# A change to a kernel

A Trainium2 kernel in raw Bass. Each change is traced through the code before it is run; then its result is given, and at the end why.

## The inputs

From the reference program:

~~~python
kernel_name = 'mk_flamingo_gated_d1_seqx_r8_4a3878'
~~~

The reference program's inputs, by name, type and shape:

~~~text
x: float32 [16, 128, 128]
ctx_1024: float32 [16, 128, 128]
g_xattn: float32 [1]
g_ffn: float32 [1]
L0_xattn_Wq: float32 [128, 128]
L0_xattn_bq: float32 [128]
L0_xattn_Wk: float32 [128, 128]
L0_xattn_bk: float32 [128]
L0_xattn_Wv: float32 [128, 128]
L0_xattn_bv: float32 [128]
L0_xattn_Wo: float32 [128, 128]
L0_xattn_bo: float32 [128]
L0_ffn_gate_w: float32 [128, 8]
L0_ffn_gate_b: float32 [8]
L0_ffn_w1: float32 [8, 128, 512]
L0_ffn_b1: float32 [8, 512]
L0_ffn_w2: float32 [8, 512, 128]
L0_ffn_b2: float32 [8, 128]
~~~

## The kernel

This version passes the check below. Parts that the changes do not touch are left out, as marked.

~~~python
import numpy as np
import concourse.bass as bass
from concourse import mybir
from contextlib import ExitStack
SEQS, QLEN, D = 16, 128, 128
HEADS, HD = 16, 8
EXPERTS, HID = 8, 512
TOKENS = SEQS * QLEN
P = 128
CHUNK = 4
CT = CHUNK * QLEN
CHUNKS = SEQS // CHUNK
# ... lines 13 to 20 left out
VZ = 2 * VW
# ... lines 22 to 24 left out
XW = D + EXPERTS
RW = 144
SCALE_AT, SHIFT_AT, TOKEN_AT = XW, XW + 1, XW + 2
WROW = HID + HC * D + HC
WARM = 10
EPS = 1e-5
GROUP = CHUNK
# ... lines 32 to 34 left out
FIRST_PACK = (("wk", D), ("bk", 1), ("wq", D), ("bq", 1), ("ident", P), ("bv", 1))
VALUE_PACK = (("wv", D),)
LATE_PACK = (("wo", D), ("wog", EXPERTS), ("gate_w", EXPERTS), ("centre", P), ("wo_rows", D), ("bo_col", 1),
# ... lines 38 to 40 left out
ROW_PACK = (("bo", D), ("bog", EXPERTS), ("gate_b", EXPERTS), ("gates", 2))
TERM_PARTS = {"q": (0, 1, 2, 0, 1, 0), "k": (0, 0, 0, 1, 1, 2)}
def build(nc, io):
# ... lines 44 to 48 left out
    with ExitStack() as ctx:
        def sb(name, shape, dt=fp32):
            return ctx.enter_context(nc.sbuf_tensor(name, shape, dt))
        def sem(name):
            return ctx.enter_context(nc.semaphore(name))
# ... lines 54 to 62 left out
        wk, bk, wq, bq, ident, bv = (field("first", FIRST_PACK, n) for n, _ in FIRST_PACK)
        wv = field("value", VALUE_PACK, "wv")
        wox = field("late", LATE_PACK, "wo", XW)
        (_, wog, gate_w, centre, wo_rows, bo_col, expert_no, region, upto, tiles_no, token_no, row_no, spare) = (
            field("late", LATE_PACK, n) for n, _ in LATE_PACK)
        upto = upto.rearrange("p (e f) -> p e f", e=EXPERTS)
        identb, before = (field("half", HALF_PACK, n) for n, _ in HALF_PACK)
        box = field("row", ROW_PACK, "bo", XW)
# ... lines 71 to 76 stand in the diff
        x = sb("x", [P, SEQS, XW])
        routed = sb("routed", [P, SEQS, RW])
        ctxT = sb("ctxT", [P, TOKENS])
        stats = sb("stats", [P, SEQS, 6])
        mv = sb("mv", [P, SEQS, 2])
        veps, shift, rstd, power, std = (sb(n, [P, SEQS]) for n in ("veps", "shift", "rstd", "power", "std"))
        stats2 = sb("stats2", [P, SEQS, 6])
        mv2 = sb("mv2", [P, SEQS, 2])
        veps2, rstd2 = sb("veps2", [P, SEQS]), sb("rstd2", [P, SEQS])
        xn = [sb(f"xn{u}", [P, CHUNK, D]) for u in range(RING)]
# ... lines 87 to 95 left out
        probs = [sb(f"probs{u}", [P, HALVES, 2, CHUNK, P]) for u in range(2)]
# ... lines 97 to 99 left out
        headsT = sb("headsT", [P, P])
# ... lines 101 to 119 left out
        R, LOADS = 6, 12
# ... lines 121 to 130 left out
        scaled = [take(D, "q") for u in range(R)]
        rowsT = [take(P, "q") for u in range(R)]
        hidT = [take(HC * P, "k").rearrange("p (c t) -> p c t", c=HC) for u in range(R)]
        result = [take(D, "k") for t in range(TILES)]
        pairs = [ctx.enter_context(nc.psum_tensor(f"pair{i}", [P, 2 * CT], fp32)) for i in range(3)]
        act_bank, dve_bank = (ctx.enter_context(nc.psum_tensor(f"bank{i}", [P, CT], fp32)) for i in (6, 7))
        bank = [pair[:, k * CT:(k + 1) * CT] for pair in pairs for k in range(2)]
# ... lines 138 to 142 left out
        projected = dve_bank[:, 256:256 + XW]
        gate_x = dve_bank[:, 392:392 + CHUNK * EXPERTS]
        ranks = dve_bank[:, 424:424 + (GROUP + 1) * EXPERTS].rearrange("p (t e) -> p t e", e=EXPERTS)
        s_first, s_wv, s_row, s_half, s_late, s_b2 = (
            sem(f"{n}_loaded") for n in ("first_pack", "value_pack", "row_pack", "half_pack", "late_pack", "b2_rows"))
        s_xin = [sem(f"x_{c}_loaded") for c in range(CHUNKS)]
        s_cin = [sem(f"ctx_{c}_loaded") for c in range(CHUNKS)]
        s_slots = [sem(f"other_slots_{c}_filled") for c in range(CHUNKS)]
        s_clear = {n: sem(f"{n}_stack_cleared") for n in "kq"}
        s_ones, s_vzero, s_azero = sem("ones_ready"), sem("v_columns_ready"), sem("act_bank_cleared")
        s_gates, s_spare = sem("gates_ready"), sem("spare_stored")
        s_veps, s_rstd, s_shift1 = sem("variance_plus_eps_ready"), sem("rstd_ready"), sem("row_shift_and_std_ready")
        s_xn = {e: sem(f"xn_ready_by_{e}") for e in ("act", "dve", "pool")}
        s_xt, s_xtc = sem("xn_transposed"), sem("xnT_ready")
        s_proj, s_high, s_rest, s_mid, s_low = (
            {n: sem(f"{n}_{what}") for n in "kq"} for what in ("projected", "high_ready", "rest_ready", "middle_ready", "low_ready"))
        s_stack = {n: [sem(f"{n}_stack_{c}_filled") for c in range(CHUNKS)] for n in "kq"}
# ... lines 160 to 166 stand in the diff
        s_s2, s_exp, s_pv, s_ot, s_ott = (sem(n) for n in (
            "shifted_halves_ready", "probs_halves_ready", "pv_done", "pv_evacuated", "pv_transposed"))
        s_rs, s_norm, s_ht, s_htc, s_wo, s_x1 = (sem(n) for n in (
            "sums_inverted", "heads_normalised", "heads_transposed", "headsT_ready", "output_projected", "x1_ready"))
        s_st2, s_ag2, s_veps2, s_rstd2 = (sem(n) for n in ("x1_stats_ready", "x1_moments_ready", "x1_veps_ready", "x1_rstd_ready"))
        s_shift, s_gexp, s_oh, s_rank, s_routed = (sem(n) for n in (
            "gate_logits_shifted", "gate_exp_ready", "choice_ready", "ranks_ready", "row_places_ready"))
        s_scat, s_scat_last = sem("first_rows_scattered"), sem("last_rows_scattered")
        s_base = sem("next_group_bases_ready")
        s_token = sem("tokens_found")
        s_again = sem("rows_read_again_marked")
        s_taba, s_tabb = sem("early_table_ready"), sem("late_table_ready")
        s_tile = [sem(f"tile_loaded_{u}") for u in range(LOADS)]
        s_out = sem("results_stored")
        s_wexp, s_b2g, s_w1 = sem("expert_weights_loaded"), sem("b2_gated"), sem("w1_in_place")
        s_z, s_tt, s_ttc, s_up, s_ra, s_rv, s_down, s_xb2, s_res = (sem(n) for n in (
            "rows_scaled", "rows_transposed", "rowsT_ready", "hidden_ready", "relu_by_act", "relu_by_dve",
            "expert_out_ready", "rows_with_b2_ready", "result_ready"))
        class Order:
            def __init__(self, eng, s):
                self.eng, self.sem, self.n, self.at = eng, s, 0, {}
            def after(self, ins):
                self.mark(ins, None)
                self.eng.wait_ge(self.sem, self.n)
            def mark(self, ins, what):
                self.n += 1
                ins.then_inc(self.sem, 1)
                self.at[what] = self.n
            def need(self, what):
                self.eng.wait_ge(self.sem, self.at[what])
        def wait(eng, s, value):
            if value > 0:
                eng.wait_ge(s, value)
        def chunk(c):
            return slice(c * CHUNK, (c + 1) * CHUNK)
        def tok(u):
            return slice(u * QLEN, (u + 1) * QLEN)
        def seq_of(n):
            return n // CHUNK, tok(n % CHUNK)
        ALL_STACK = 16 * TERMS
        LAG_MT, LAG_S2, LAG_PV, LAG_HT = 1, 3, 4, 5
        ACT_ROWS = 2
        FRONT_K, FRONT_Q, FRONT_G = {2: 2, 6: 3}, {3: 2, 7: 3}, {4: 2, 8: 3}
        ROUTE, PLACE = {9: 0, 13: 1}, {11: 0}
        def items(n):
            return [n - lag if 0 <= n - lag < SEQS else None for lag in (0, LAG_MT, LAG_S2, LAG_PV, LAG_HT)]
# ... lines 213 to 233 left out
        late_turned, late_projected = bank[2 * spare_pair], bank[2 * spare_pair + 1][:, 0:XW]
# ... lines 235 to 245 left out
        def group(g):
            return slice(g * GROUP, (g + 1) * GROUP)
        def out_place(t):
            if t < EARLY - 1:
                return bank[6][:, t * D:(t + 1) * D]
            return bank[5 + (t - EARLY + 1) % 2][:, 0:D]
        block = ctx.enter_context(nc.Block())
        @block.sync
        def _(sp):
            def load_x(c):
                sp.dma_start(x[:, chunk(c), 0:D], io["x"][:, chunk(c), :]).then_inc(s_xin[c], 16)
# ... lines 257 to 289 left out
            def padding():
                sp.dma_start(b2g[:, :, :].rearrange("p e d -> p (e d)"), io["b2"].to_broadcast([P, EXPERTS * D])).then_inc(s_b2, 16)
# ... lines 292 to 307 left out
            def load_tile(t):
                first = sp.value_load(tab[0:1, TILES + t:TILES + t + 1], min_val=0, max_val=EXPERTS * CAP)
                wait(sp, s_z, t - LOADS + 1)
# ... lines 311 to 322 left out
        def _(pool):
            order = Order(pool, s_pool)
            G = nc.gpsimd
            order.after(G.memset(power[:, :], -0.5))
            G.memset(kst[:, 0].rearrange("p g t -> p (g t)").bitcast(fp32), 0.0).then_inc(s_clear["k"], 1)
            G.memset(vall[:, :, :, VW:VZ + VW], 0.0)
            G.memset(vall[:, :, :, VZ + VW + HD:2 * VZ], 1.0)
            G.memset(vall[:, :, :, HD:VW], 1.0).then_inc(s_vzero, 1)
            def powers(c):
                pool.wait_ge(s_veps, c + 1)
                G.tensor_tensor(rstd[:, chunk(c)], veps[:, chunk(c)], power[:, chunk(c)], ALU.pow).then_inc(s_rstd, 1)
                pool.wait_ge(s_rstd, c + 1)
                order.after(G.tensor_tensor(shift[:, chunk(c)], mv[:, chunk(c), 0], rstd[:, chunk(c)], ALU.mult))
                order.after(G.tensor_scalar(shift[:, chunk(c)], shift[:, chunk(c)], -1.0, 0.0, ALU.mult, ALU.add))
                G.tensor_tensor(std[:, chunk(c)], veps[:, chunk(c)], rstd[:, chunk(c)], ALU.mult).then_inc(s_shift1, 1)
            def normalise(c):
                wait(pool, s_xt, c - RING + 1)
                for b in range(CHUNK):
                    at = c * CHUNK + b
                    ins = G.tensor_scalar(xn[c % RING][:, b, :], x[:, at, 0:D], rstd[:, at:at + 1], shift[:, at:at + 1],
                                          ALU.mult, ALU.add)
                ins.then_inc(s_xn["pool"], 1)
            def lower_parts(n, c):
                pool.wait_ge(s_rest[n], c + 1)
                if c >= RING:
                    pool.wait_ge(s_stack[n][c - RING], ALL_STACK)
                order.after(G.tensor_copy(part[n][c % RING][:, 1, :], rest[n][c % RING][:, :]))
                G.tensor_tensor(part[n][c % RING][:, 2, :], rest[n][c % RING][:, :], part[n][c % RING][:, 1, :], ALU.subtract)\
                 .then_inc(s_low[n], 1)
            def add_bias(c):
# ... lines 353 to 358 stand in the diff
                 .then_inc(s_xb, 1)
            def powers2(g, of=None):
                of = of or group(g)
                pool.wait_ge(s_veps2, g + 1)
                G.tensor_tensor(rstd2[:, of], veps2[:, of], power[:, of], ALU.pow).then_inc(s_rstd2, 1)
            def scatter(seqs):
                for t in seqs:
                    pool.wait_ge(s_routed, t // GROUP + 1)
                    pool.indirect_dma_start(rows_dram, bass.IndirectOffsetOnAxis(ap=rowpos[:, t:t + 1], axis=0),
                                            routed[:, t, :], None).then_inc(s_scat if t < SEQS - GROUP else s_scat_last, 16)
            def split_max(n):
                pool.wait_ge(s_mx, HALVES * (n + 1))
                wait(pool, s_mt, n - 1)
                order.after(G.tensor_copy(nmax[n % 2][:, :, 0, :], smax[n % 2][:, :, :]))
                G.tensor_tensor(nmax[n % 2][:, :, 1, :], smax[n % 2][:, :, :], nmax[n % 2][:, :, 0, :], ALU.subtract)\
                 .then_inc(s_nm, 1)
            def gate_b2():
                pool.wait_ge(s_b2, 16)
                G.tensor_scalar(b2g[:, :, :].rearrange("p e d -> p (e d)"), b2g[:, :, :].rearrange("p e d -> p (e d)"),
                                gates[:, 1:2], 0.0, ALU.mult, ALU.add).then_inc(s_b2g, 1)
# ... lines 379 to 424 left out
            def find_tokens(t):
# ... lines 426 to 428 left out
                G.tensor_tensor(token[:, t:t + 1], rows[t][:, TOKEN_AT:TOKEN_AT + 1].bitcast(i32), again[:, t:t + 1], ALU.add)\
# ... lines 430 to 439 left out
        def _(act):
            A = nc.scalar.activation
# ... lines 442 to 444 left out
            A(junk[:, :], onesb[:, 0:1], ACT.Exp)
# ... lines 446 to 450 left out
            def high(n, c):
# ... lines 452 to 454 left out
                A(part[n][c % RING][:, 0, :], front_bank(n, c), ACT.Identity, bias=bk if n == "k" else bq)\
                    .then_inc(s_high[n], 1)
            def middle(n):
                act.wait_ge(s_rest[n], 1)
                A(part[n][0][:, 1, :], rest[n][0][:, :], ACT.Copy).then_inc(s_mid[n], 1)
            def turn_out(c):
                act.wait_ge(s_xt, c + 1)
                wait(act, s_xg, c - RING + 1)
                A(xnT[c % RING][:, :], turned_bank(c), ACT.Copy).then_inc(s_xtc, 1)
            def values(c):
                act.wait_ge(s_v, c + 1)
                for r in range(2):
                    at = r * (VZ + VW)
                    ins = A(vall[:, chunk(c), :, at:at + HD].rearrange("p b j d -> p (b j) d"),
                            value_bank(c).rearrange("p (m r d) -> p m r d", r=2, d=HD)[:, :, r, :], ACT.Copy)
# ... lines 470 to 473 left out
            A(xn[0][:, 3, :], x[:, 3, 0:D], ACT.Identity, bias=shift[:, 3:4], scale=rstd[:, 3:4]).then_inc(s_xn["act"], 1)
# ... lines 475 to 482 left out
            A(gates[:, :], gate_in, ACT.Tanh).then_inc(s_gates, 1)
# ... lines 484 to 488 left out
            A(act_bank[:, :].rearrange("p (k d) -> p k d", d=P), spare[:, 0:P].unsqueeze(1).to_broadcast([P, CHUNK, P]), ACT.Copy)\
                .then_inc(s_azero, 1)
            def exponent(s, t):
                if t == 0:
                    wait(act, s_pv, s - 1)
                act.wait_ge(s_s2, HALVES * s + t + 1)
                A(probs[s % 2][:, t].rearrange("p h g q -> p (h g q)"), pairs[home["shifted", s, t]][:, :], ACT.Exp,
                  scale=HD ** -0.5).then_inc(s_exp, 1)
            def gate_exp(g):
                act.wait_ge(s_shift, g + 1)
                A(escore[:, group(g), :], shifted[:, group(g), :], ACT.Exp).then_inc(s_gexp, 1)
            def copy_max(m, turned=max_turned):
                wait(act, s_mrow[m % 4], 16 * (m // 4))
                if m >= 2:
                    act.wait_ge(s_mrow[(m - 2) % 4], 16 * ((m - 2) // 4 + 1))
                A(nmaxT[m % 2][:, :], turned, ACT.Copy).then_inc(s_mtc, 1)
            def copy_sums(v, out=pv_out):
# ... lines 506 to 513 stand in the diff
                    exponent(s, 0)
                if v is not None:
                    act.wait_ge(s_pv, v + 1)
                if m is not None:
                    act.wait_ge(s_mt, m + 1)
                if h is not None:
                    act.wait_ge(s_ht, h + 1)
                if v is not None:
                    copy_sums(v)
                if h is not None:
# ... lines 524 to 529 stand in the diff
                    act.dma_start(qst[6:P:32, c, :, u], nmaxT[m % 2][:, :]).then_inc(s_mrow[m % 4], 16)
                if n - 1 in ROUTE:
                    gate_exp(ROUTE[n - 1])
                if s is not None:
                    exponent(s, 1)
                if n in FRONT_K:
                    high("k", FRONT_K[n])
                    turn_out(FRONT_K[n])
                if n in FRONT_Q:
                    high("q", FRONT_Q[n])
                    values(FRONT_Q[n])
            exponent(13, 0)
            act.wait_ge(s_ht, 12)
# ... lines 543 to 551 stand in the diff
            act.wait_ge(s_ht, 13)
            copy_heads(12, late_heads)
# ... lines 554 to 559 stand in the diff
            act.wait_ge(s_ht, 14)
# ... lines 561 to 570 stand in the diff
            def scale_rows(t):
                act.wait_ge(s_tile[t % LOADS], 16 * (t // LOADS + 1))
                wait(act, s_tt, t - R + 1)
                A(scaled[t % R], rows[t][:, 0:D], ACT.Identity, bias=rows[t][:, SHIFT_AT:SHIFT_AT + 1],
                  scale=rows[t][:, SCALE_AT:SCALE_AT + 1]).then_inc(s_z, 1)
            def turn_rows(t):
                act.wait_ge(s_tt, t + 1)
                wait(act, s_up, t - R + 1)
                A(rowsT[t % R], bank[0][:, 0:P], ACT.Copy).then_inc(s_ttc, 1)
            def relu(t):
                act.wait_ge(s_up, t + 1)
                wait(act, s_down, t - R + 1)
                for c in range(HC if t < EARLY else HC - 1):
                    ins = A(hidT[t % R][:, c, :], bank[1 + t % 2][:, c * P:(c + 1) * P], ACT.Relu,
                            bias=w1cur[t % R][:, HID + c:HID + c + 1])
# ... lines 586 to 603 left out
        def _(dve):
            order = Order(dve, s_chain)
# ... lines 606 to 613 left out
            V.memset(routed[:, :, SCALE_AT:RW], 0.0)
            def first_stats(c):
                dve.wait_ge(s_xin[c], 16)
                for b in range(c * CHUNK, (c + 1) * CHUNK):
                    ins = V.bn_stats(stats[:, b, :], x[:, b, 0:D])
                order.after(ins)
                for b in range(c * CHUNK, (c + 1) * CHUNK):
                    ins = V.bn_aggr(mv[:, b, :], stats[:, b, :])
                order.after(ins)
                V.tensor_scalar(veps[:, chunk(c)], mv[:, chunk(c), 1], EPS, None, ALU.add).then_inc(s_veps, 1)
            def take_rest(n, c):
                dve.wait_ge(s_high[n], c + 1)
                wait(dve, s_low[n], c - RING + 1)
                V.scalar_tensor_tensor(out=rest[n][c % RING][:, :], in0=front_bank(n, c), scalar=bk if n == "k" else bq,
                                       in1=part[n][c % RING][:, 0, :], op0=ALU.add, op1=ALU.subtract).then_inc(s_rest[n], 1)
# ... lines 629 to 631 left out
            def x_gate(c, where):
                V.tensor_tensor(x[:, chunk(c), D:XW], where.rearrange("p (t e) -> p t e", e=EXPERTS),
                                std[:, chunk(c)].unsqueeze(2).to_broadcast([P, CHUNK, EXPERTS]), ALU.mult).then_inc(s_xg, 1)
            first_stats(0)
            dve.wait_ge(s_rstd, 1)
            for b in range(CHUNK - 1):
                ins = V.tensor_scalar(xn[0][:, b, :], x[:, b, 0:D], mv[:, b, 0:1], rstd[:, b:b + 1], ALU.subtract, ALU.mult)
# ... lines 639 to 649 left out
            V.tensor_copy(routed[:, :, TOKEN_AT].bitcast(i32), token_no.bitcast(i32))
            first_stats(3)
            take_rest("q", 1)
            def first_gates():
# ... lines 654 to 660 left out
                dve.wait_ge(s_gates, 1)
            turned = pv_turned.rearrange("p (j w) -> p j w", w=32)[:, :, 0:VZ].rearrange("p j (r d) -> p j r d", r=2)
            def maxima(q, t):
                if t == 0:
                    wait(dve, s_nm, q - 1)
                dve.wait_ge(s_s1, HALVES * q + t + 1)
# ... lines 667 to 675 stand in the diff
            def second_veps(g, of=None):
                of = of or group(g)
                dve.wait_ge(s_ag2, of.stop)
                V.tensor_scalar(veps2[:, of], mv2[:, of, 1], EPS, None, ALU.add).then_inc(s_veps2, 1)
            GE = [P, GROUP, EXPERTS]
            def wide(a):
                return a.unsqueeze(2).to_broadcast(GE)
# ... lines 683 to 690 stand in the diff
                order.need("logit")
                order.mark(V.tensor_tensor(logit[:, of, :], logit[:, of, :], all_rows(gate_b), ALU.add), "logit")
            def sort_logits(g):
                order.need("logit")
                for t in range(g * GROUP, (g + 1) * GROUP):
                    ins = V.max(top[:, t, :], logit[:, t, :])
                order.mark(ins, "top")
            def shift_logits(g):
                of = group(g)
# ... lines 700 to 707 left out
            def take_best(g):
                of = group(g)
                order.need("found")
                order.mark(V.tensor_copy(best2[:, of, :], found[:, of, 0:2]), "best")
            def how_far_apart(g):
                of = group(g)
                order.need("best")
                order.mark(V.tensor_tensor(apart[:, of], best2[:, of, 1], best2[:, of, 0], ALU.subtract), "apart")
            def take_lead(g):
                of = group(g)
                dve.wait_ge(s_gexp, g + 1)
                order.need("apart")
                order.mark(V.scalar_tensor_tensor(out=lead[:, of], in0=escore[:, of, 1], scalar=0.0, in1=apart[:, of],
                                                  op0=ALU.is_gt, op1=ALU.mult), "lead")
            def pick_later(g):
                of = group(g)
                order.need("lead")
                order.mark(V.scalar_tensor_tensor(out=pickno[:, of], in0=lead[:, of], scalar=0.0, in1=best2[:, of, 0],
                                                  op0=ALU.max, op1=ALU.add), "pick")
            def mark_choice(g):
                order.need("pick")
                V.tensor_tensor(chosenb[g][:, 0:GROUP, :], all_rows(expert_no), wide(pickno[:, group(g)]), ALU.is_equal)\
                 .then_inc(s_oh, 1)
            def sum_scores(g):
                of = group(g)
                V.reduce_sum(esum[:, of], escore[:, of, :], axis=AX.X)
                V.scalar_tensor_tensor(out=w_a[:, of], in0=lead[:, of], scalar=0.0, in1=escore[:, of, 1],
                                       op0=ALU.is_gt, op1=ALU.mult)
                order.mark(V.scalar_tensor_tensor(out=w_b[:, of], in0=lead[:, of], scalar=0.0, in1=escore[:, of, 0],
                                                  op0=ALU.is_le, op1=ALU.mult), "sums")
            def invert_sums(g):
                of = group(g)
                order.need("sums")
                V.reciprocal(erec[:, of], esum[:, of])
                order.mark(V.tensor_tensor(weight[:, of], w_a[:, of], w_b[:, of], ALU.add), "weight")
            def weigh_rows(g):
                of = group(g)
                order.need("weight")
                order.mark(V.tensor_tensor(weight[:, of], weight[:, of], erec[:, of], ALU.mult), "weight")
            def scale_rows(g):
                of = group(g)
                order.need("weight")
                order.mark(V.tensor_tensor(routed[:, of, SCALE_AT], weight[:, of], rstd2[:, of], ALU.mult), "scale")
            def shift_rows(g):
                of = group(g)
                order.need("scale")
                V.scalar_tensor_tensor(out=routed[:, of, SHIFT_AT], in0=mv2[:, of, 0], scalar=-1.0, in1=routed[:, of, SCALE_AT],
# ... lines 755 to 760 stand in the diff
                order.mark(ins, "logit")
                order.need("logit")
                for t in seqs:
                    ins = V.max(top[:, t, :], logit[:, t, :])
                order.mark(ins, "top")
                order.need("top")
                of = slice(seqs[0], seqs[-1] + 1)
                ins = V.tensor_tensor(shifted[:, of, :], top[:, of, :], top[:, of, 0:1].to_broadcast([P, len(seqs), EXPERTS]),
                                      ALU.subtract)
                if seqs[-1] == SEQS - 1:
                    ins.then_inc(s_shift, 1)
                for t in seqs:
# ... lines 773 to 785 left out
            def add_bases(g, ranks=ranks):
                of = group(g)
                order.mark(V.tensor_tensor(hit[:, of, :], ranks[:, 0:GROUP, :], all_rows(base(g)), ALU.add), "hit")
                V.tensor_tensor(base(g + 1), ranks[:, GROUP, :], base(g), ALU.add).then_inc(s_base, 1)
            def keep_chosen(g):
                of = group(g)
                order.need("hit")
                order.mark(V.tensor_tensor(hit[:, of, :], hit[:, of, :], chosenb[g][:, 0:GROUP, :], ALU.mult), "hit")
            def sum_places(g):
                of = group(g)
                order.need("hit")
                order.mark(V.reduce_sum(place[:, of], hit[:, of, :], axis=AX.X), "place")
            def round_places(g):
                of = group(g)
# ... lines 800 to 807 left out
            def past_ends(tiles, of_each):
                shape = [P, tiles, EXPERTS]
                order.after(V.tensor_tensor(tab8[:, :, :], upto, of_each.unsqueeze(1).to_broadcast(E88), ALU.mult))
# ... lines 811 to 814 left out
                if tiles == LATE:
                    V.tensor_tensor(past_limit[:, :, :], past[:, :, :], limit_step[:, :].unsqueeze(1).to_broadcast(shape), ALU.mult)
                order.after(V.tensor_tensor(past[:, 0:tiles, :], past[:, 0:tiles, :],
                                            adjust[:, :].unsqueeze(1).to_broadcast(shape), ALU.mult))
                order.after(V.reduce_sum(tile_r[:, 0:tiles], past[:, 0:tiles, :], axis=AX.X))
            def count_rows():
                dve.wait_ge(s_base, GROUPS - 1)
# ... lines 822 to 828 left out
            def adjust_starts():
                order.need("full")
                order.mark(V.tensor_scalar(adjust[:, :], full[:, :], -float(P), float(CAP), ALU.mult, ALU.add), "adjust")
            def spread_full():
                order.mark(V.tensor_tensor(tab8[:, :, :], upto, full[:, :].unsqueeze(1).to_broadcast(E88), ALU.mult), "ends")
# ... lines 834 to 844 left out
            def step_past():
                order.need("tile_e")
                order.need("adjust")
                order.mark(V.tensor_tensor(past[:, 0:EARLY, :], past[:, 0:EARLY, :],
                                           adjust[:, :].unsqueeze(1).to_broadcast(early_shape), ALU.mult), "past")
                order.mark(V.tensor_scalar(tile_at[:, 0:EARLY], tiles_no[:, 0:EARLY], float(P), float(P), ALU.mult, ALU.add), "tile_at")
# ... lines 851 to 855 left out
            def write_starts():
# ... lines 857 to 859 left out
                V.tensor_tensor(tab[:, TILES:TILES + EARLY], tile_at[0:1, 0:EARLY], tile_r[0:1, 0:EARLY], ALU.add).then_inc(s_taba, 1)
            def early_done():
                order.after(V.tensor_tensor(behind[:, :], full[:, :], ends[:, :], ALU.subtract))
                order.after(V.tensor_scalar(behind[:, :], behind[:, :], float(EARLY), 0.0, ALU.add, ALU.max))
                order.after(V.tensor_tensor(done[:, 0:EXPERTS], behind[:, :], full[:, :], ALU.min))
                order.after(V.tensor_tensor(behind[:, :], done[:, 1:EXPERTS + 1], done[:, 0:EXPERTS], ALU.subtract))
                V.tensor_scalar(first_at[:, :], done[:, 0:1], float(P), float(P), ALU.mult, ALU.add)
            def late_table():
                dve.wait_ge(s_base, GROUPS)
                V.tensor_tensor(limit_step[:, :], limit[:, 1:EXPERTS + 1], limit[:, 0:EXPERTS], ALU.subtract)
                order.after(V.scalar_tensor_tensor(out=count_i[:, :], in0=limit[:, 0:EXPERTS], scalar=float(P - 1), in1=region,
                                                   op0=ALU.add, op1=ALU.subtract))
# ... lines 872 to 875 left out
                order.after(V.tensor_scalar(adjust[:, :], adjust[:, :], float(P), float(CAP), ALU.mult, ALU.add))
                past_ends(LATE, left[:, :])
                order.after(V.tensor_scalar(tile_at[:, :], tiles_no[:, 0:LATE], float(P), first_at[:, 0:1], ALU.mult, ALU.add))
                order.after(V.tensor_tensor(tile_r[:, :], tile_at[:, :], tile_r[:, :], ALU.add))
                order.after(V.reduce_sum(tile_end[:, :], past_limit[:, :, :], axis=AX.X))
                order.after(V.tensor_scalar(tile_end[:, :], tile_end[:, :], limit[:, 0:1], -float(P), ALU.add, ALU.add))
                V.tensor_scalar(tab[:, EARLY:TILES], tile_e[0:1, :], float(EXPERTS - 1), None, ALU.min)
                V.tensor_tensor(tab[:, TILES + EARLY:2 * TILES], tile_r[0:1, :], tile_end[0:1, :], ALU.min).then_inc(s_tabb, 1)
                order.after(V.tensor_tensor(tile_at[:, :], tile_r[:, :], tile_end[:, :], ALU.subtract))
                V.tensor_scalar(again[:, EARLY:TILES], tile_at[:, :], row_no, float(TOKENS), ALU.is_gt, ALU.mult).then_inc(s_again, 1)
            def weighted_heads(v):
                V.reciprocal(rsum[:, :, :], turned[:, :, :, HD]).then_inc(s_rs, 1)
                dve.wait_ge(s_rs, v + 1)
# ... lines 889 to 904 stand in the diff
                if g1 is not None:
                    shift_logits(g1)
                    find_experts(g1)
                if g2 is not None:
                    pick_later(g2)
# ... lines 910 to 917 stand in the diff
                    sum_places(g3)
                    shift_rows(g3)
                maxima(q, 1)
                if n == 0:
                    first_gates()
                if g0 is not None:
                    scale_logits(g0)
# ... lines 925 to 930 left out
                if j >= 0 and g0 is None:
                    gather_moments(j)
                if g0 is not None:
                    bias_logits(g0)
# ... lines 935 to 946 left out
                if h is not None:
                    dve.wait_ge(s_wo, h + 1)
                if n in FRONT_G:
                    dve.wait_ge(s_xgp, FRONT_G[n] - 1)
                if n in PLACE:
                    dve.wait_ge(s_rank, PLACE[n] + 1)
# ... lines 953 to 959 stand in the diff
                    sort_logits(g0)
                if g1 is not None:
                    take_lead(g1)
                if g2 is not None:
                    add_bases(g2)
                    weigh_rows(g2)
# ... lines 966 to 983 stand in the diff
            second_veps(2)
            dve.wait_ge(s_ott, 13)
            weighted_heads(12)
            dve.wait_ge(s_ott, 14)
# ... lines 988 to 996 stand in the diff
            find_experts(2)
            take_best(2)
            how_far_apart(2)
            take_lead(2)
            pick_later(2)
# ... lines 1002 to 1008 left out
            sum_places(2)
            scale_rows(2)
            shift_rows(2)
            round_places(2)
            dve.wait_ge(s_ott, 15)
# ... lines 1014 to 1022 stand in the diff
            spread_full()
            dve.wait_ge(s_ott, 16)
# ... lines 1025 to 1042 stand in the diff
            logits_of((12, 13, 14), 4)
            logits_of((15,), 5)
            take_best(3)
            how_far_apart(3)
            early_done()
            weigh(GROUPS - 1)
# ... lines 1049 to 1053 left out
            def copy_w1(t, e):
                wait(dve, s_up, t - R + 1)
                wait(dve, s_ra, t - R + 1)
                V.tensor_copy(w1cur[t % R], wexp[:, ds(e, 1), HC * D:WROW].rearrange("p a w -> p (a w)")).then_inc(s_w1, 1)
            def add_b2(t, e):
                dve.wait_ge(s_tile[t % LOADS], 16 * (t // LOADS + 1))
                V.tensor_tensor(result[t], rows[t][:, 0:D], b2g[:, ds(e, 1), :].rearrange("p a d -> p (a d)"), ALU.add)\
                 .then_inc(s_xb2, 1)
            def relu(t):
# ... lines 1063 to 1065 left out
                V.tensor_scalar(hidT[t % R][:, c, :], bank[3 + t % 2][:, 0:P], w1cur[t % R][:, HID + c:HID + c + 1], 0.0,
                                ALU.add, ALU.max).then_inc(s_rv, 1)
            def add_out(t):
                dve.wait_ge(s_down, max(t + 1, EARLY - 1))
                dve.wait_ge(s_xb2, t + 1)
                V.scalar_tensor_tensor(out=result[t], in0=out_place(t), scalar=gates[:, 1:2], in1=result[t],
                                       op0=ALU.mult, op1=ALU.add).then_inc(s_res, 1)
# ... lines 1073 to 1092 left out
        def _(pe):
            M, T = nc.tensor.matmul, nc.tensor.transpose
            def project_k(c):
                pe.wait_ge(s_cin[c], 16)
                M(front_bank("k", c), wk, ctxT[:, c * CT:(c + 1) * CT], start=True, stop=True).then_inc(s_proj["k"], 1)
            def turn_x(c):
                for t in range(CHUNK):
                    ins = T(turned_bank(c)[:, t * P:(t + 1) * P], xn[c % RING][:, t, :], ident)
                ins.then_inc(s_xt, 1)
            def project_q(c):
                pe.wait_ge(s_xtc, c + 1)
                M(front_bank("q", c), wq, xnT[c % RING][:, :], start=True, stop=True).then_inc(s_proj["q"], 1)
            def project_v(c):
                for b in range(CHUNK):
                    at = c * CHUNK + b
                    ins = M(value_bank(c)[:, b * D:(b + 1) * D], ctxT[:, at * QLEN:(at + 1) * QLEN], wv, start=True, stop=True)
                ins.then_inc(s_v, 1)
            def gate_of_x(c, where):
                for b in range(CHUNK):
                    ins = M(where[:, b * EXPERTS:(b + 1) * EXPERTS], xnT[c % RING][:, tok(b)], gate_w, start=True, stop=True)
                return ins
            def keep_warm(times, where=bank[5]):
                for k in range(times):
                    M(where, onesb[:, :], onesb[:, 0:1].to_broadcast([P, CT]), start=True, stop=True)
# ... lines 1117 to 1127 left out
            M(bank[7][:, 0:EXPERTS], centre, gate_w, start=True, stop=True).then_inc(s_gwp, 1)
# ... lines 1129 to 1132 left out
            M(bank[7][:, 8:16], wo_rows, gwc[:, :], start=True, stop=True)
            M(bank[7][:, 16:24], bo_col.to_broadcast([P, P]), gwc[:, :], start=True, stop=True)
# ... lines 1135 to 1162 left out
            def scores(q, t):
                c, u = seq_of(q)
                if q % CHUNK == 0 and t == 0:
# ... lines 1166 to 1170 left out
                for g in range(CHUNK * t, CHUNK * (t + 1)):
                    for hp in range(2):
                        at = CT * hp + P * (g % CHUNK)
                        ins = M(out[:, at:at + P], qst[rows64(hp), c, g, u], kst[rows64(hp), c, g, u], start=True, stop=True)
                ins.then_inc(s_s1, 1)
            def shifted_scores(s, t):
# ... lines 1177 to 1181 left out
                for g in range(CHUNK * t, CHUNK * (t + 1)):
                    for hp in range(2):
                        at = CT * hp + P * (g % CHUNK)
                        ins = M(out[:, at:at + P], kst[rows64(hp), c, g, u], qst[rows64(hp), c, g, u], start=True, stop=True)
                ins.then_inc(s_s2, 1)
            def rank(g, ranks=ranks):
                pe.wait_ge(s_oh, g + 1)
                M(ranks, before, chosenb[g][:, :, :], start=True, stop=False)
                for b in range(GROUP):
                    ins = M(ranks[:, b + 1:, :], onesb[:, :], chosenb[g][:, b:b + 1, :].to_broadcast([P, GROUP - b, EXPERTS]),
                            start=False, stop=b == GROUP - 1)
                ins.then_inc(s_rank, 1)
            def weigh_values(v, pv_out=pv_out):
                pe.wait_ge(s_exp, HALVES * (v + 1))
                pe.wait_ge(s_vc, v // CHUNK + 1)
                for half in range(HALVES):
                    for r in range(2):
                        for j in range(CHUNK):
                            ins = M(pv_out[32 * j:32 * j + VZ, half, :], vall[:, v, CHUNK * half + j, VZ * r:VZ * (r + 1)],
# ... lines 1201 to 1205 left out
            def turn_heads(h, out=heads_turned):
                pe.wait_ge(s_norm, h + 1)
                T(out, heads_out[:, :, :, :].rearrange("p j r d -> p (j r d)"), ident).then_inc(s_ht, 1)
            def turn_sums(v):
                pe.wait_ge(s_ot, v + 1)
                for half in range(HALVES):
# ... lines 1212 to 1219 stand in the diff
                    shifted_scores(s, 0)
                scores(q, 0)
                if m is not None or v is not None or h is not None:
                    if n == LAG_MT:
                        pe.wait_ge(s_azero, 1)
                    wait(pe, s_ot, n - LAG_PV)
                    wait(pe, s_mtc, n - LAG_MT)
                    wait(pe, s_htc, n - LAG_HT)
# ... lines 1228 to 1247 left out
                if n in FRONT_Q:
                    c = FRONT_Q[n]
                    pair_free(("q", c, 0))
                    project_v(c)
                    project_q(c)
                if v is not None or h is not None or n in FRONT_G or n in PLACE:
# ... lines 1254 to 1259 stand in the diff
                    turn_sums(v)
                if h is not None:
                    project_out(h)
                if n in FRONT_G:
                    gate_of_x(FRONT_G[n], gate_x).then_inc(s_xgp, 1)
                if n in PLACE:
                    rank(PLACE[n])
# ... lines 1267 to 1269 left out
            turn_max(15, late_max)
            turn_heads(11, late_heads)
            pe.wait_ge(s_ot, 12)
            pe.wait_ge(s_mtc, 15)
            pe.wait_ge(s_htc, 11)
# ... lines 1275 to 1280 stand in the diff
            shifted_scores(14, 1)
            pe.wait_ge(s_base, 2)
            turn_sums(12)
            weigh_values(13)
            pe.wait_ge(s_mtc, 16)
# ... lines 1286 to 1291 stand in the diff
            shifted_scores(15, 1)
            pe.wait_ge(s_ot, 14)
            weigh_values(14)
            pe.wait_ge(s_exp, HALVES * 15 + 1)
            rank(2, late_ranks)
            weigh_values(15, late_sums)
# ... lines 1298 to 1318 stand in the diff
            def turn_rows(t):
                pe.wait_ge(s_z, t + 1)
                wait(pe, s_ttc, t)
                T(bank[0][:, 0:P], scaled[t % R], ident).then_inc(s_tt, 1)
            def up(t):
                pe.wait_ge(s_ttc, t + 1)
                pe.wait_ge(s_w1, t + 1)
                wait(pe, s_ra, t - 1)
                wait(pe, s_rv, t - 1 - EARLY)
                for c in range(HC):
                    out = bank[1 + t % 2][:, c * P:(c + 1) * P] if t < EARLY or c < HC - 1 else bank[3 + t % 2][:, 0:P]
                    ins = M(out, w1cur[t % R][:, c * P:(c + 1) * P], rowsT[t % R], start=True, stop=True)
                ins.then_inc(s_up, 1)
            def down(t):
# ... lines 1333 to 1339 left out
                for c in range(HC):
                    ins = M(out_place(t), hidT[t % R][:, c, :], wexp[:, ds(e, 1), c * D:(c + 1) * D].rearrange("p a d -> p (a d)"),
# ... lines 1342 to 1350 left out
def kernel(x, ctx_1024, g_xattn, g_ffn, L0_xattn_Wq, L0_xattn_bq, L0_xattn_Wk, L0_xattn_bk, L0_xattn_Wv, L0_xattn_bv,
# ... lines 1352 to 1355 left out
    a = {k: np.asarray(v) for k, v in dict(
        x=x, ctx=ctx_1024, wq=L0_xattn_Wq, bq=L0_xattn_bq, wk=L0_xattn_Wk, bk=L0_xattn_bk, wv=L0_xattn_Wv,
        bv=L0_xattn_bv, wo=L0_xattn_Wo, bo=L0_xattn_bo, gw=L0_ffn_gate_w, gb=L0_ffn_gate_b, w1=L0_ffn_w1,
        b1=L0_ffn_b1, w2=L0_ffn_w2, b2=L0_ffn_b2, gx=g_xattn, gf=g_ffn).items()}
    def by_parity(w):
        return w.reshape(PAIRS, 2, HD, -1).transpose(1, 2, 0, 3).reshape(D, -1)
# ... lines 1362 to 1366 left out
    values = {
        "wq": by_parity(a["wq"]).T, "wk": by_parity(a["wk"]).T, "wv": a["wv"].T, "wo": a["wo"].T,
        "wog": np.zeros((D, EXPERTS), f), "wo_rows": a["wo"], "bo_col": a["bo"][:, None], "bog": np.zeros((1, EXPERTS), f),
        "centre": (np.eye(D) - np.full((D, D), 1 / D)).astype(f),
        "bq": by_parity(a["bq"]), "bk": by_parity(a["bk"]), "bv": a["bv"][:, None], "bo": a["bo"][None],
        "gates": np.concatenate([a["gx"], a["gf"]])[None], "gate_w": a["gw"], "gate_b": a["gb"][None],
        "ident": np.eye(P, dtype=f), "identb": np.eye(P, dtype=ml_dtypes.bfloat16),
# ... lines 1374 to 1380 left out
    arrays = {
# ... lines 1382 to 1384 left out
        "x": a["x"].transpose(1, 0, 2), "ctxT": a["ctx"].transpose(2, 0, 1).reshape(D, TOKENS),
        "wexp": np.concatenate([a["w2"].reshape(EXPERTS, HC, P, D).transpose(0, 2, 1, 3).reshape(EXPERTS, P, HC * D), a["w1"],
# ... lines 1387 to 1394 left out
    io["out"] = nc.dram_tensor("out", [TOKENS, D], mybir.dt.float32, kind="ExternalOutput").ap()
    build(nc, io)
    r = run_bass_kernel_spmd(nc, [feed], core_ids=[0])
    return r.results[0]["out"].reshape(SEQS, QLEN, D)
~~~

## The check

Each version is built for the chip and then run in the instruction-level simulator with its race detector on. The run must end, and the outputs must be finite and agree with the reference within bounds. A version can fail by a data race, a semaphore race, a deadlock, NaN or inf, wrong values, a read of memory that it has not written, or a refusal by the build. The simulator fills memory that was never written with NaN and refuses most reads of bytes that still belong to an earlier tile.

## Change 1, to the kernel above

~~~diff
--- before.py
+++ after.py
@@ -71,6 +71,7 @@
         _, bog, gate_b, gate_in = (field("row", ROW_PACK, n) for n, _ in ROW_PACK)
         gates = sb("gates", [P, 2])
         junk = sb("junk", [P, 1])
+        bvg = sb("bvg", [P, 1])
         onesb = sb("onesb", [P, P], bf16)
         gwc = sb("gwc", [P, EXPERTS])
         b2g = sb("b2g", [P, EXPERTS, D])
@@ -160,7 +161,7 @@
         s_v, s_vc = sem("v_projected"), sem("v_ready")
         s_gwp, s_gwc, s_gox, s_wog = (sem(n) for n in ("gate_centred", "gwc_ready", "gate_products_ready", "wog_ready"))
         s_xgp, s_xg, s_xb = sem("x_gate_products_ready"), sem("x_gate_ready"), sem("x_plus_bias_ready")
-        s_pool, s_chain = sem("pool_own_order"), sem("dve_own_order")
+        s_pool, s_chain, s_bvg = sem("pool_own_order"), sem("dve_own_order"), sem("gated_v_bias_ready")
         s_s1, s_mx, s_nm, s_mt, s_mtc = (sem(n) for n in (
             "score_halves_ready", "maxima_halves_taken", "max_split", "max_transposed", "max_copied"))
         s_mrow = [sem(f"max_rows_stored_{u}") for u in range(4)]
@@ -353,6 +354,7 @@
                 if c == 0:
                     pool.wait_ge(s_gates, 1)
                     pool.wait_ge(s_wog, 1)
+                    G.tensor_tensor(bvg[:, :], bv, gates[:, 0:1], ALU.mult).then_inc(s_bvg, 1)
                     order.after(G.tensor_tensor(box, box, gates[:, 0:1].to_broadcast([P, XW]), ALU.mult))
                 pool.wait_ge(s_xg, c + 1)
                 G.tensor_tensor(x[:, chunk(c), :], x[:, chunk(c), :], box.unsqueeze(1).to_broadcast([P, CHUNK, XW]), ALU.add)\
@@ -506,8 +508,14 @@
                 wait(act, s_ott, v - 1)
                 A(oT[v % 2][:, :, :], out, ACT.Copy).then_inc(s_ot, 1)
             def copy_heads(h, turned=heads_turned):
+                if h == 0:
+                    act.wait_ge(s_gates, 1)
+                    act.wait_ge(s_bvg, 1)
                 wait(act, s_wo, h)
-                A(headsT[:, :], turned, ACT.Identity, bias=bv).then_inc(s_htc, 1)
+                A(headsT[:, :], turned, ACT.Identity, bias=bvg[:, :], scale=gates[:, 0:1]).then_inc(s_htc, 1)
+            def copy_x1(h, projected=projected):
+                act.wait_ge(s_st2, h + 1)
+                A(routed[:, h, 0:XW], projected, ACT.Copy).then_inc(s_x1, 1)
             for n in range(SEQS):
                 q, m, s, v, h = items(n)
                 if s is not None:
@@ -524,6 +532,10 @@
                     copy_heads(h)
                 if m is not None:
                     copy_max(m)
+                if h is not None and h > 0:
+                    act.wait_ge(s_xg, len([k for k in FRONT_G if k < n]) + 2)
+                    wait(act, s_base, len([k for k in PLACE if k < n]))
+                    copy_x1(h - 1)
                 if m is not None and m < ACT_ROWS:
                     c, u = seq_of(m)
                     act.wait_ge(s_mtc, m + 1)
@@ -543,9 +555,11 @@
             act.wait_ge(s_mt, 16)
             copy_max(15, late_max)
             copy_heads(11, late_heads)
+            copy_x1(10)
             exponent(13, 1)
             act.wait_ge(s_pv, 13)
             copy_sums(12)
+            copy_x1(11, late_projected)
             exponent(14, 0)
             act.wait_ge(s_pv, 14)
             copy_sums(13)
@@ -554,6 +568,7 @@
             exponent(14, 1)
             exponent(15, 0)
             gate_exp(2)
+            copy_x1(12, late_projected)
             exponent(15, 1)
             act.wait_ge(s_pv, 15)
             copy_sums(14)
@@ -561,10 +576,13 @@
             copy_heads(13, late_heads)
             act.wait_ge(s_pv, 16)
             copy_sums(15, late_sums)
+            copy_x1(13, late_projected)
             act.wait_ge(s_ht, 15)
             copy_heads(14, late_heads)
+            copy_x1(14, late_projected)
             act.wait_ge(s_ht, 16)
             copy_heads(15, late_heads)
+            copy_x1(15, late_projected)
             def copy_w1(t):
                 e = act.value_load(tab[0:1, t:t + 1], min_val=0, max_val=EXPERTS - 1)
                 A(w1cur[t % R], wexp[:, ds(e, 1), HC * D:WROW].rearrange("p a w -> p (a w)"), ACT.Copy).then_inc(s_w1, 1)
@@ -667,9 +685,8 @@
                 V.reduce_max(smax[q % 2][:, :, CHUNK * t:CHUNK * (t + 1)],
                              pairs[home["score", q, t]][:, :].rearrange("p (h g k) -> p h g k", h=2, g=CHUNK), axis=AX.X)\
                     .then_inc(s_mx, 1)
-            def moments(j):
-                dve.wait_ge(s_x1, j + 1)
-                V.bn_stats(stats2[:, j, :], routed[:, j, 0:D]).then_inc(s_st2, 1)
+            def moments(j, projected=projected):
+                V.bn_stats(stats2[:, j, :], projected[:, 0:D]).then_inc(s_st2, 1)
             def gather_moments(j):
                 dve.wait_ge(s_st2, j + 1)
                 V.bn_aggr(mv2[:, j, :], stats2[:, j, :]).then_inc(s_ag2, 1)
@@ -683,8 +700,9 @@
             def all_rows(a):
                 return a.unsqueeze(1).to_broadcast(GE)
             def scale_logits(g):
+                of = group(g)
                 dve.wait_ge(s_rstd2, g + 1)
-                of = group(g)
+                dve.wait_ge(s_x1, of.stop)
                 order.mark(V.tensor_tensor(logit[:, of, :], routed[:, of, D:XW], wide(rstd2[:, of]), ALU.mult), "logit")
             def bias_logits(g):
                 of = group(g)
@@ -755,6 +773,7 @@
                                        op0=ALU.mult, op1=ALU.mult)
             def logits_of(seqs, count):
                 dve.wait_ge(s_rstd2, count)
+                dve.wait_ge(s_x1, seqs[-1] + 1)
                 for t in seqs:
                     ins = V.scalar_tensor_tensor(out=logit[:, t, :], in0=routed[:, t, D:XW], scalar=rstd2[:, t:t + 1], in1=gate_b,
                                                  op0=ALU.mult, op1=ALU.add)
@@ -889,16 +908,11 @@
                 wait(dve, s_ht, v)
                 V.tensor_tensor(heads_out[:, :, :, :], turned[:, :, :, 0:HD],
                                 rsum[:, :, :].unsqueeze(3).to_broadcast([P, PAIRS, 2, HD]), ALU.mult).then_inc(s_norm, 1)
-            def add_x(h, projected=projected):
-                dve.wait_ge(s_xb, h // CHUNK + 1)
-                V.scalar_tensor_tensor(out=routed[:, h, 0:XW], in0=projected, scalar=gates[:, 0:1], in1=x[:, h, :],
-                                       op0=ALU.mult, op1=ALU.add).then_inc(s_x1, 1)
             for n in range(SEQS):
                 q, m, s, v, h = items(n)
                 g0, g1, g2, g3 = (ROUTE.get(n - k) for k in range(4))
                 j = n - LAG_HT - 1
                 if g0 is not None:
-                    moments(j)
                     gather_moments(j)
                     second_veps(g0)
                 maxima(q, 0)
@@ -910,8 +924,6 @@
                 if g3 is not None:
                     keep_chosen(g3)
                     scale_rows(g3)
-                if j >= 0 and g0 is None:
-                    moments(j)
                 if g2 is not None:
                     mark_choice(g2)
                 if g3 is not None:
@@ -953,7 +965,7 @@
                 if v is not None:
                     weighted_heads(v)
                 if h is not None:
-                    add_x(h)
+                    moments(h)
                 if n in FRONT_G:
                     x_gate(FRONT_G[n], gate_x)
                 if g0 is not None:
@@ -966,18 +978,16 @@
             dve.wait_ge(s_ott, 12)
             dve.wait_ge(s_wo, 11)
             weighted_heads(11)
-            add_x(10)
+            moments(10)
             weigh_rows(1)
-            moments(10)
             gather_moments(10)
             dve.wait_ge(s_rank, 2)
             add_bases(1)
             scale_rows(1)
             dve.wait_ge(s_wo, 12)
-            add_x(11, late_projected)
+            moments(11, late_projected)
             keep_chosen(1)
             shift_rows(1)
-            moments(11)
             sum_places(1)
             gather_moments(11)
             round_places(1)
@@ -988,9 +998,8 @@
             weighted_heads(13)
             scale_logits(2)
             dve.wait_ge(s_wo, 13)
-            add_x(12, late_projected)
+            moments(12, late_projected)
             bias_logits(2)
-            moments(12)
             sort_logits(2)
             gather_moments(12)
             shift_logits(2)
@@ -1014,9 +1023,8 @@
             weighted_heads(14)
             count_rows()
             dve.wait_ge(s_wo, 14)
-            add_x(13, late_projected)
+            moments(13, late_projected)
             count_tiles()
-            moments(13)
             count_full()
             gather_moments(13)
             adjust_starts()
@@ -1025,18 +1033,16 @@
             weighted_heads(15)
             sum_ends()
             dve.wait_ge(s_wo, 15)
-            add_x(14, late_projected)
+            moments(14, late_projected)
             mark_past()
-            moments(14)
             number_experts()
             gather_moments(14)
             step_past()
             second_veps(3, slice(12, 15))
             sum_steps()
             dve.wait_ge(s_wo, 16)
-            add_x(15, late_projected)
+            moments(15, late_projected)
             write_experts()
-            moments(SEQS - 1)
             write_starts()
             gather_moments(SEQS - 1)
             second_veps(3, slice(15, 16))
@@ -1212,8 +1218,10 @@
                     ins = T(pv_turned[:, half * P:(half + 1) * P], oT[v % 2][:, half, :], ident)
                 ins.then_inc(s_ott, 1)
             def project_out(h, out=projected):
+                pe.wait_ge(s_xb, h // CHUNK + 1)
+                M(out, ident, x[:, h, :], start=True, stop=False)
                 pe.wait_ge(s_htc, h + 1)
-                M(out, headsT[:, :], wox, start=True, stop=True).then_inc(s_wo, 1)
+                M(out, headsT[:, :], wox, start=False, stop=True).then_inc(s_wo, 1)
             for n in range(SEQS):
                 q, m, s, v, h = items(n)
                 if s is not None:
@@ -1254,6 +1262,7 @@
                     pe.wait_ge(s_vc, 2)
                     wait(pe, s_norm, n - LAG_PV)
                     wait(pe, s_x1, n - LAG_HT)
+                    wait(pe, s_st2, n - LAG_HT)
                     wait(pe, s_xg, len([k for k in FRONT_G if k < n]) + 2)
                     wait(pe, s_base, len([k for k in PLACE if k < n]))
                 if v is not None:
@@ -1275,6 +1284,7 @@
             weigh_values(12)
             pe.wait_ge(s_norm, 12)
             pe.wait_ge(s_x1, 11)
+            pe.wait_ge(s_st2, 11)
             rank(1)
             project_out(11, late_projected)
             shifted_scores(14, 0)
@@ -1286,6 +1296,7 @@
             turn_heads(12, late_heads)
             turn_sums(13)
             pe.wait_ge(s_x1, 12)
+            pe.wait_ge(s_st2, 12)
             project_out(12, late_projected)
             shifted_scores(15, 0)
             turn_heads(13, late_heads)
@@ -1298,21 +1309,25 @@
             pe.wait_ge(s_norm, 14)
             turn_sums(14)
             pe.wait_ge(s_x1, 13)
+            pe.wait_ge(s_st2, 13)
             project_out(13, late_projected)
             pe.wait_ge(s_htc, 14)
             turn_heads(14, late_heads)
             pe.wait_ge(s_norm, 15)
             turn_sums(15)
             pe.wait_ge(s_x1, 14)
+            pe.wait_ge(s_st2, 14)
             project_out(14, late_projected)
             pe.wait_ge(s_htc, 15)
             turn_heads(15, late_heads)
             pe.wait_ge(s_x1, 15)
+            pe.wait_ge(s_st2, 15)
             project_out(15, late_projected)
             pe.wait_ge(s_ot, 16)
             pe.wait_ge(s_veps2, GROUPS + 1)
             keep_warm(12, bank[2 * home["shifted", SEQS - 1, 0]])
             pe.wait_ge(s_x1, SEQS)
+            pe.wait_ge(s_st2, SEQS)
             rank(GROUPS - 1)
             keep_warm(2, bank[2 * home["shifted", SEQS - 1, 0]])
             pe.wait_ge(s_wexp, 16 * EXPERTS)
~~~

### Trace

1. The diff, hunk by hunk.
- New SBUF `bvg` [P,1] and new semaphore `s_bvg`.
- Pool `add_bias(0)` writes `bvg = bv * gates[:,0:1]`.
- ACT `copy_heads` applies scale `gates[:,0:1]` and bias `bvg`, with two waits at h=0. New ACT `copy_x1` copies `projected` to `routed[:, h, 0:XW]` and increments `s_x1`. It is called in the loop as `copy_x1(h - 1)` and six times in the tail.
- DVE `moments` reads PSUM `projected[:, 0:D]`. `add_x` is removed. `scale_logits` and `logits_of` gain `s_x1` waits.
- PE `project_out` becomes two matmuls, with ident times `x` first. `s_st2` waits are added beside the `s_x1` waits.

2. Arithmetic. The old value was gate·(headsT@wox)+x, with headsT = turned+bv. ACT now forms gate·turned + gate·bv, because an ACTIVATE computes func(scale·in+bias). The matmul is linear, so headsT@wox already carries the gate. `M(out, ident, x[:, h, :], start=True, stop=False)` gives identᵀ·x = x, shape [128,136], 544 bytes per partition, inside one bank. Both operands are fp32 SBUF. Columns D:XW of `x` are included, as before. The value is unchanged apart from rounding.

3. Could the accumulation be broken by another `start=True` in bank 7? Between the two matmuls PE issues only `pe.wait_ge(s_htc, h + 1)`. `gate_of_x` and `rank` come after project_out, and turn_sums before it. The Trainium skill's PSUM page says the first-matmul flag clears bits across the whole bank, but no such matmul intervenes. The second matmul adds to x. Closed.

4. Who writes `bvg` before its first read? Pool writes it and increments `s_bvg` to 1. ACT at h=0 (n=5) executes `act.wait_ge(s_bvg, 1)`. `gates` is written by ACT itself, and `act.wait_ge(s_gates, 1)` covers its own pipeline. The `bv` field comes in the first pack. Pool reads it after `s_gates` and `s_wog`; the load waits on those chains are left out. The neighbouring box instruction neither reads nor writes `bvg`, so it needs no order with it.

5. Could ACT or PE at n=5 block the work that `add_bias(0)` needs? It needs `s_gates`, `s_wog` and `s_xg >= 1`. DVE calls `first_gates()` at n=0, and the ACT `s_gates` increment stands before the loop. The Pool position of `add_bias(0)` is left out. The former consumer was DVE in the same n=5; the consumer is now PE, and ACT for `bvg`. No printed line makes Pool need something later than this. For h=8 (n=13) PE wants `s_xb >= 3`, with x_gate(2) at n=4. For h=12 it wants 4, with x_gate(3) at n=8.

6. Does the early ident matmul collide in bank 7 with DVE reading `pv_turned`? PE issues `turn_sums(v)` and then project_out(h). DVE in iteration n first does `dve.wait_ge(s_wo, h + 1)`, then the xgp and rank waits, and only then weighted_heads(v). The DVE reads therefore follow both matmuls. Reads of the previous trip are closed by `wait(pe, s_norm, n - LAG_PV)`. In the tail, `s_wo, 11` precedes weighted_heads(11).

7. ACT reading bank 7 against DVE. At n=9, ACT copies h−1=3. It waits `s_xg` ≥ 2+2 = 4, so x_gate(3) of n=8 is finished. It waits `s_base` ≥ 0 and `s_st2` ≥ 4, and moments(3) follows weighted_heads(4) on the strict-FIFO DVE. DVE touches bank 7 again only after PE's n=9 writes, and PE waits `s_x1` ≥ 4 before those. At n=12, PLACE trip 11 gives `s_base` ≥ 1, so the ranks are read first. At n=6 the copy is h=0 with `s_xg` ≥ 3. ScalarE and VectorE are never in the bank together, which the PSUM page makes an error even for two reads.

8. Could PE overwrite `projected` too early? At n, PE waits `s_x1` ≥ n−5 and `s_st2` ≥ n−5. These are the copies and statistics of heads 0..h−1. Neither semaphore has two incrementing engines: ACT alone raises `s_x1`, DVE alone `s_st2`. There is no ambiguous count.

9. Deadlock in the loop? PE at n waits for copy_x1(h−1), which ACT issues after needing `s_pv`, `s_mt` and `s_ht` of trip n. The ordering wait on `s_ot`, `s_mtc` and `s_htc` at n−1 values stands in PE's earlier section, where the matmuls and transposes feeding those counts are issued. DVE's moments(h−1) belongs to trip n−1. DVE scale_logits(0) at n=9 wants `s_x1` ≥ 4, met by ACT's copy_x1(3) at n=9; at n=13 it wants 8, met by copy_x1(7). ACT gate_exp at n=10 comes after copy_x1(4), which needs only DVE trip 9. No cycle.

10. First write to `late_projected`. The ident matmul of project_out(11) no longer waits for `s_htc` 12 before touching the spare pair. Is an order lost? PE waits `s_x1, 11` first, and copy_x1(10) stands after `copy_heads(11, late_heads)` on ACT, so the same ACT history is covered. Closed by that wait.

11. Tail, by counts. ACT copy_x1(11) needs `s_st2` 12, hence DVE past rank(1) and `s_wo` 12. PE reaches both on `s_x1, 11` and `s_htc` 12. Project_out(12) needs `s_x1` 12, from ACT before exponent(14,0). `gate_exp(2)` precedes copy_x1(12) and needs DVE shift_logits(2), after moments(12) on `s_wo` 13. DVE's scale_logits(2) wants `s_x1` 12, available. Copy_x1(13) needs project_out(13), which needs `s_x1` 13 and `s_htc` 14, both earlier on ACT. Copy_x1(14) and copy_heads(15) order with project_out(15) on 15 and `s_htc` 16. Every wait points backwards.

12. Banks in the tail. `late_heads` and `late_ranks` placements are left out. turn_heads(15) could run beside the old DVE read of `late_projected` (14) in the passing code, so these are separate banks. Is rank(2, late_ranks) able to overlap ACT's copy_x1(12)? `s_oh` 3 and `s_exp` 31 do not order it after that copy. It matters only if `late_ranks` shares the spare bank. The wait on exponent(15,0) right before it fits a place in the pair that exponent frees, but the defining line is not printed.

13. Readers of `routed`. scale_logits waits `s_x1` at of.stop (4, 8, 12) and logits_of waits 15 and 16. `s_routed` follows them, so Pool scatters come after ACT's copies. The DVE memset and token column use columns from XW on, disjoint from 0:XW. Before PE reuses banks for the experts it waits `s_x1` and `s_st2` at 16.

14. Legality. bn_stats takes one PSUM input, ACT reads PSUM and writes fp32 SBUF, and Pool touches SBUF only. The default arguments name views defined above. SBUF growth is tiny.

15. Weighing. No certain fault was found. The riskiest new access is ACT's read of bank 7, closed by `act.wait_ge(s_st2, h + 1)` with the `s_xg` and `s_base` waits, and on PE by `wait(pe, s_x1, n - LAG_HT)`. The remainder is the unseen place of `late_ranks` and of `add_bias` on Pool. The forecast is a pass.

Verdict before the run: it passes the check (chance of passing: 84 in 100).

### Result

The version passed the check. It also gave the right result on a Trainium2 chip.

## Why change 1 passed

A near version failed with a data race:

~~~text
PsumBankConflict: PSUM bank conflict (core 0): Activation READ(bank7) and the earlier DVE READ(bank7) both use PSUM bank 7, partitions 0-31, and nothing orders them: the earlier instruction is DVE instruction #81 and engine Activation is only synchronized with DVE instructions through #80.
Prior Instruction I-1699 : DVE BNStats out=[dt.float32@stats2_set:[[96, 128], [1, 6]]] in=[dt.float32@bank7_set+256:[[512, 128], [1, 128]]]  update:S[x1_stats_ready]++1
[cut]
~~~

From that version to this one:

~~~diff
--- before.py
+++ after.py
@@ -515,5 +515,5 @@
                 A(headsT[:, :], turned, ACT.Identity, bias=bvg[:, :], scale=gates[:, 0:1]).then_inc(s_htc, 1)
             def copy_x1(h, projected=projected):
-                act.wait_ge(s_wo, h + 1)
+                act.wait_ge(s_st2, h + 1)
                 A(routed[:, h, 0:XW], projected, ACT.Copy).then_inc(s_x1, 1)
             for n in range(SEQS):
@@ -534,4 +534,6 @@
                     copy_max(m)
                 if h is not None and h > 0:
+                    act.wait_ge(s_xg, len([k for k in FRONT_G if k < n]) + 2)
+                    wait(act, s_base, len([k for k in PLACE if k < n]))
                     copy_x1(h - 1)
                 if m is not None and m < ACT_ROWS:
~~~

The easiest place to break is bank 7. `projected` is a slice of `dve_bank`; DVE reads it in `moments`, and ACT now reads it in `copy_x1`. One `s_wo` increment from `project_out` makes the data ready for both engines, but orders neither against the other. The Trainium skill's PSUM page counts ScalarE and VectorE reads of one bank and quadrant at once as a collision.

`act.wait_ge(s_st2, h + 1)` keeps it right, since `moments` increments `s_st2` on its own `bn_stats`. The near version had `act.wait_ge(s_wo, h + 1)` there. Its message names exactly that pair: an Activation read of bank 7 and I-1699, a DVE BNStats at bank7+256 that updates `x1_stats_ready`, with ACT synchronized only through DVE #80 and the read being #81.

The added `s_xg` and `s_base` waits cover the other DVE reads of the bank, in `x_gate` and `add_bases`, which follow `moments` within a trip. No run isolates them. PE's next write waits for both readers, through `wait(pe, s_x1, n - LAG_HT)` and `wait(pe, s_st2, n - LAG_HT)`. In the kernel before the change, DVE alone read `projected`, so there was no second engine's read to order against it.

The trace in hindsight. Step 7 decided it: it found the new ACT read of bank 7 against DVE's reads and closed it with `s_st2`, `s_xg` and `s_base`. Its counts recount correctly: at n=9, `s_xg` is 2+2 = 4 and `s_base` 0; at n=12, `s_base` is 1. Step 8 closes PE's overwrite. Steps 4, 5 and 12 rested partly on left-out lines: the loads behind `bv`, the place of `add_bias(0)` on Pool, and the bank of `late_ranks`. The pass shows no hang and no reported race from these. Step 12's missing order between `rank(2, late_ranks)` and `copy_x1(12)` stands; that it is harmless because the banks differ is likely, not printed.

To carry over. When a PSUM read moves from the engine that owned the bank to a second engine, order the two readers on the first reader's own completion semaphore, not only on the matmul's. Then check every other access the first engine makes to that bank, and make the next writer wait for both.
